# A change to a kernel

A Trainium2 kernel in raw Bass. Each change is traced through the code before it is run; then its result is given, and at the end why.

## The inputs

From the reference program:

~~~python
kernel_name = 'mk_perceiver_d2_seqx_r2_98d705'
~~~

The reference program's inputs, by name, type and shape:

~~~text
x: float32 [4, 128, 512]
ctx_1024: float32 [4, 2048, 512]
mask_1x1xSxS2_bk0: bool [1, 1, 128, 2048]
L0_xattn_Wq: float32 [512, 512]
L0_xattn_bq: float32 [512]
L0_xattn_Wk: float32 [512, 512]
L0_xattn_bk: float32 [512]
L0_xattn_Wv: float32 [512, 512]
L0_xattn_bv: float32 [512]
L0_xattn_Wo: float32 [512, 512]
L0_xattn_bo: float32 [512]
L0_attn_w_attn: float32 [512, 2056]
L0_attn_w_proj: float32 [1024, 512]
L0_attn_ln_w: float32 [64]
L0_ffn_rw1: float32 [512, 2048]
L0_ffn_rb1: float32 [2048]
L0_ffn_rw2: float32 [2048, 8]
L0_ffn_rb2: float32 [8]
L0_ffn_w1: float32 [8, 512, 2048]
L0_ffn_b1: float32 [8, 2048]
L0_ffn_w2: float32 [8, 2048, 512]
L0_ffn_b2: float32 [8, 512]
L1_xattn_Wq: float32 [512, 512]
L1_xattn_bq: float32 [512]
L1_xattn_Wk: float32 [512, 512]
L1_xattn_bk: float32 [512]
L1_xattn_Wv: float32 [512, 512]
L1_xattn_bv: float32 [512]
L1_xattn_Wo: float32 [512, 512]
L1_xattn_bo: float32 [512]
L1_xattn_gamma: float32 [512]
L1_xattn_beta: float32 [512]
L1_attn_ln_w: float32 [512]
L1_attn_ln_b: float32 [512]
L1_attn_tmk: float32 [512]
L1_attn_tmv: float32 [512]
L1_attn_tmr: float32 [512]
L1_attn_decay_w: float32 [512]
L1_attn_Wk: float32 [512, 512]
L1_attn_Wv: float32 [512, 512]
L1_attn_Wr: float32 [512, 512]
L1_attn_Wo: float32 [512, 512]
L1_ffn_router_w: float32 [512, 8]
L1_ffn_router_b: float32 [8]
L1_ffn_we_gate: float32 [8, 512, 512]
L1_ffn_we_up: float32 [8, 512, 512]
L1_ffn_we_down: float32 [8, 512, 512]
~~~

## The kernel

This version passes the check below. Parts that the changes do not touch are left out, as marked.

~~~python
from contextlib import ExitStack
import numpy as np
import concourse.bass as bass
from concourse import mybir
from concourse.alu_op_type import AluOpType as ALU
ACT = mybir.ActivationFunctionType
AX = mybir.AxisListType
F32 = mybir.dt.float32
F32R = mybir.dt.float32r
U8 = mybir.dt.uint8
U32 = mybir.dt.uint32
P = 128
D = 512
C = D // P
NB = 4
# ... lines 16 to 22 left out
QH, KVH, RD = 16, 8, 64
NE = 8
# ... lines 25 to 27 left out
class Mem:
# ... lines 29 to 32 left out
    def sb(self, name, shape, dt=F32):
        return self.ctx.enter_context(self.nc.sbuf_tensor(f"{self.stage}_{name}", shape, dt))
# ... lines 35 to 41 left out
class Steps:
    def __init__(self, engine, sem, turn=0, per_turn=0):
        self.engine, self.sem, self.base, self.n = engine, sem, turn * per_turn, 0
    def then(self, ins):
        self.mark(ins)
        self.engine.wait_ge(self.sem, self.base + self.n)
    def mark(self, ins):
        ins.then_inc(self.sem, 1)
        self.n += 1
    def wait(self):
        self.engine.wait_ge(self.sem, self.base + self.n)
def f32(ap):
    return ap.bitcast(F32)
# ... lines 55 to 58 left out
def keep_busy(pe, k, bank, n):
    for _ in range(2 * n):
        pe.matmul(bank[:, 0:2 * P], k["warm"][:, 0:P], k["warm"][:], start=True, stop=True)
# ... lines 62 to 79 left out
def finish_rows(nc, dve, k, squared, n, twice=False):
# ... lines 81 to 112 left out
def stage_cross(nc, k, name, t, L, x, x_in, mask, norm, prefetch):
# ... lines 114 to 121 left out
    LAG = 2
# ... lines 123 to 127 left out
    with ExitStack() as ctx:
# ... lines 129 to 163 left out
        var_done, std_done, xn_done, x_turned, xT_done = (sem(s) for s in ("var", "std", "xn_done", "x_turned", "xT_done"))
# ... lines 165 to 172 left out
        ps = k["ps"]
        S, TB, OB, KV = ps[0:4], ps[4:6], ps[6], ps[7]
# ... lines 175 to 184 left out
        if norm:
            gamma_row, beta_row = spare[:, 2, :], spare[:, 3, :]
            y = (spare[:, 0, :], spare[:, 1, :], spare[:, 3, :], pr[:, 0, 0, :])
            yvar, ystd, summed, squared = (sem(s) for s in ("yvar", "ystd", "summed", "squared"))
        with nc.Block() as block:
# ... lines 190 to 278 left out
            def _(pe):
# ... lines 280 to 294 left out
                def project_v(g, n):
# ... lines 296 to 302 left out
                    to = TB[at] if at < LAG else KV
# ... lines 304 to 454 left out
            def _(dve):
# ... lines 456 to 475 left out
                def normalise():
                    dve.wait_ge(std_done, 1)
                    s.then(nc.vector.reciprocal(rstd[:], std[:]))
                    for b in range(NB):
                        nc.vector.tensor_scalar(xn[:, b, :], x[:, b, :], row_mv[:, b, 0:1], rstd[:, b:b + 1],
                                                ALU.subtract, ALU.mult).then_inc(xn_done, 1)
                def keep_xT():
                    for c in (2, 3):
                        dve.wait_ge(x_turned, c + 1)
                        nc.vector.tensor_copy(xT[:, c, :], S[c][:]).then_inc(xT_done, 1)
                def hide():
                    dve.wait_ge(m_in, 16)
                    s.then(nc.vector.reduce_max(many[:], mraw, AX.X))
                    nc.vector.tensor_scalar(manyr, k["ones"][:], many[:, 0:1], None, ALU.mult).then_inc(any_done, 1)
                    dve.wait_ge(wv_cut, C)
                    nc.vector.tensor_scalar(hidden, mraw, 1.0, -NEG, ALU.subtract, ALU.mult).then_inc(hidden_done, 1)
                def keep_q(c):
# ... lines 493 to 495 left out
                    if masked:
# ... lines 497 to 499 left out
                        s.wait()
                    s.then(nc.vector.tensor_copy(qhi[:, c, :], qf[:, c, :]))
                    nc.vector.tensor_tensor(qlo[:, c, :], qf[:, c, :], f32(qhi[:, c, :]), ALU.subtract).then_inc(q_done, 1)
# ... lines 503 to 524 left out
                def keep_output(u):
# ... lines 526 to 532 left out
                    to = acc[:, b % 2, :] if i == 0 else part[:, i % 2, :]
                    dve.wait_ge(o_turned, u + 1)
                    nc.vector.tensor_copy(to[:, o * P:(o + 1) * P], OB[:, P:2 * P]).then_inc(oc_done, 1)
                def join_block(u):
# ... lines 537 to 540 left out
                    nc.vector.tensor_tensor(new.rearrange("p (h d) -> p h d", h=HPT), OB[:, P:2 * P].rearrange("p (h d) -> p h d", h=HPT),
                                            wn[:, 1, o * HPT:(o + 1) * HPT].unsqueeze(2).to_broadcast([P, HPT, HD]), ALU.mult).then_inc(oc_done, 1)
# ... lines 543 to 545 left out
                def fold_max(g):
                    b, i = g // NCH, g % NCH
                    dve.wait_ge(max_done, HPT * C * (g + 1))
                    s.wait()
                    old = nmax[:, b % 2, 0, :] if i == 1 else low_run[:, (i - 1) % 2, :]
                    new, here = low_run[:, i % 2, :], nmax[:, b % 2, i, :]
                    s.then(nc.vector.tensor_tensor(new, old, here, ALU.min))
                    after(dve, wt_done, 3 * b + i - 1)
                    nc.vector.tensor_tensor(gap[:, 0, :], new, old, ALU.subtract).then_inc(gap_done, 1)
                    nc.vector.tensor_tensor(gap[:, 1, :], new, here, ALU.subtract).then_inc(gap_done, 1)
# ... lines 556 to 651 left out
                if norm:
                    measure_out(2)
                    s.wait()
# ... lines 655 to 657 left out
                    s.wait()
# ... lines 659 to 667 left out
            def _(act):
# ... lines 669 to 695 left out
                def keep_xT():
                    for c in (0, 1):
                        act.wait_ge(x_turned, c + 1)
                        nc.scalar.copy(xT[:, c, :], S[c][:]).then_inc(xT_done, 1)
                def high_k(g, o):
                    act.wait_ge(k_made, C * g + o + 1)
                    nc.scalar.activation(khi[:, g % 2, o, :], KV[:], ACT.Identity, bias=bk_col[:, o:o + 1]).then_inc(khi_done, 1)
# ... lines 703 to 714 left out
                def exponent(u, h):
# ... lines 716 to 721 left out
                    nc.scalar.activation(pr[:, u % 2, h, :], S[h][:], ACT.Exp, bias=nmax[:, b % 2, i, at:at + 1],
                                         scale=-1.0 if masked else 1.0,
# ... lines 724 to 737 left out
                def keep_a(b, half):
                    act.wait_ge(a_turned, 2 * b + half + 1)
                    after(act, out_made, b)
                    for c in (0, 1):
                        at = 2 * half + c
                        src = TB[half][:, c * P:(c + 1) * P] if b == NB - 1 else OB[:, (2 + c) * P:(3 + c) * P]
                        nc.scalar.activation(aT[:, at, :], src, ACT.Identity, bias=bv_col[:, at:at + 1]).then_inc(aT_done, 1)
# ... lines 745 to 801 left out
def stage_retention(nc, k, t, x, x_out, slots, prefetch):
# ... lines 803 to 806 left out
    with ExitStack() as ctx:
# ... lines 808 to 837 left out
        S = {}
# ... lines 839 to 844 left out
        ps, ps2 = k["ps"], k["ps2"]
# ... lines 846 to 849 left out
        with nc.Block() as block:
            @block.sync
            def _(sp):
# ... lines 853 to 867 left out
                if x_out is not None:
                    for b in range(NB):
                        sp.wait_ge(S["res"], b + 1)
                        sp.dma_start(x_out[b], x[:, b, :]).then_inc(S["stored"], 16)
                    sp.wait_ge(S["stored"], 16 * NB)
# ... lines 873 to 884 left out
            def _(pe):
# ... lines 886 to 946 left out
                def numerators(b):
                    for i in range(4):
                        pe.wait_ge(S["squared"], 4 * b + (i + 1 if b == NB - 1 else 4))
# ... lines 950 to 1002 left out
            def _(act):
# ... lines 1004 to 1019 left out
                def gates(b):
                    act.wait_ge(S["gate_in"], b + 1)
                    nc.scalar.activation(gate[:, 2, :], gate[:, 1, :], ACT.Exp, scale=-1.0).then_inc(S["e_gate"], 1)
# ... lines 1023 to 1029 left out
                def decays(b):
                    for i in range(2):
                        act.wait_ge(S["decay_made"], 2 * b + i + 1)
                        nc.scalar.activation(decay[:, i * 4:(i + 1) * 4, :].rearrange("p h s -> p (h s)"), ps[6 + i][:],
                                             ACT.Exp, scale=0.5).then_inc(S["decay_exp"], 1)
                def magnitudes(b):
                    for r in range(2):
                        act.wait_ge(S["scores"], 2 * b + r + 1)
                        nc.scalar.activation(s_abs[:, r * KVH:(r + 1) * KVH, :], ps2[r][:].rearrange("p (h s) -> p h s", s=P), ACT.Abs,
                                             scale=float(RD) ** -0.5).then_inc(S["abs"], 1)
                def squares(b):
                    act.wait_ge(S["r_ready"], b + 1)
                    nc.scalar.square(s_abs[:], u[:]).then_inc(S["squared"], 4)
# ... lines 1043 to 1048 left out
                def last_squares():
                    for i in range(4):
# ... lines 1051 to 1054 left out
                        last.then_inc(S["squared"], 1)
# ... lines 1056 to 1058 left out
                def weigh_output(half):
                    act.wait_ge(S["wp_in"], 16)
                    act.wait_ge(S["lnw_in"], 16 * (P // RD))
                    for c in range(half * C, (half + 1) * C):
                        nc.scalar.activation(wp[:, c, :], wp[:, c, :], ACT.Identity, scale=lnw[:, 0:1]).then_inc(S["wp_done"], 1)
# ... lines 1064 to 1118 left out
            def _(dve):
                s = Steps(dve, S["lstep"])
                def normalise(b):
                    nc.vector.tensor_scalar(xn[:, b, :], x[:, b, :], mv[:, b, 0:1], rstd[:, b:b + 1],
                                            ALU.subtract, ALU.mult).then_inc(S["xn"], 1)
# ... lines 1124 to 1136 left out
                def cut_decay(b):
# ... lines 1138 to 1141 left out
                    nc.vector.tensor_tensor(cut[:], later[:].unsqueeze(1).to_broadcast([P, KVH, P]),
                                            gate[:, 5, :].unsqueeze(2).to_broadcast([P, KVH, P]), ALU.mult).then_inc(S["cut"], 1)
                def rotate_first():
# ... lines 1145 to 1150 left out
                    s.wait()
# ... lines 1152 to 1157 left out
                    s.wait()
                    halves = [tile[:, QH:ROT].rearrange("p (r j) d -> p r j d", r=2) for tile in (qkr, qks)]
                    nc.vector.tensor_tensor(kr[:].rearrange("p (j r) d -> p r j d", r=2), halves[0], halves[1], ALU.add).then_inc(S["rotated"], 1)
                def rotate(b):
                    dve.wait_ge(S["proj_read"], b * NPJ + 2)
                    turn_pairs(slice(0, QH))
                    s.wait()
# ... lines 1165 to 1173 left out
                    s.wait()
# ... lines 1175 to 1178 left out
                    s.wait()
# ... lines 1180 to 1183 left out
                    nc.vector.tensor_tensor(cut[:], later[:].unsqueeze(1).to_broadcast([P, KVH, P]),
                                            gate[:, 5, :].unsqueeze(2).to_broadcast([P, KVH, P]), ALU.mult).then_inc(S["cut"], 1)
                def weigh(b):
                    dve.wait_ge(S["decay_exp"], 2 * b + 2)
                    s.then(nc.vector.tensor_tensor(decay[:], decay[:], causal[:].unsqueeze(1).to_broadcast([P, KVH, P]), ALU.mult))
                    for r in range(2):
# ... lines 1190 to 1194 left out
                        if b == NB - 1:
                            half = slice(r * KVH, (r + 1) * KVH)
                            s.wait()
                            s.then(nc.vector.tensor_reduce(um[:, half], u[:, half, :], AX.X, ALU.max))
                            nc.vector.reciprocal(ru[:, half], um[:, half]).then_inc(S["r_ready"], 1)
                    if b < NB - 1:
                        s.wait()
# ... lines 1202 to 1205 left out
                def standardise(b, at, n):
# ... lines 1207 to 1213 left out
                    s.wait()
# ... lines 1215 to 1217 left out
                    for i, four, num in groups:
                        nc.vector.tensor_tensor(yc[:, four, :], num[:, :, 0:RD],
                                                col[:, 2, four].unsqueeze(2).to_broadcast([P, 4, RD]), ALU.subtract).then_inc(S["num_read"], 1)
# ... lines 1221 to 1226 left out
                def scale(b, at, n):
# ... lines 1228 to 1271 left out
def stage_experts(nc, k, name, t, x, x_out, xg, od, layer, prefetch, second):
    HT = HID // P if layer == 0 else C
    GR = HT // C
    MORE = (2 * TOK - 1) // P
    NT = NE + MORE
    NG = NT * GR
    RW = 7 if layer == 0 else 4
    first = layer == 0
# ... lines 1280 to 1297 left out
    with ExitStack() as ctx:
        m = Mem(nc, ctx, name, k["spent"])
        big = m.sb("big", [P, C * HID] if first else [P, (NT - 1) * D])
        rows_in = big[:, 0:(NT - 1) * D].rearrange("p (i d) -> p i d", i=NT - 1)
# ... lines 1302 to 1310 left out
        xThi, xTlo = m.sb("xThi", [P, 2, C * P], F32R), m.sb("xTlo", [P, 2, C * P], F32R)
        hc, act_h = xT[:, 0:2, :], xT[:, 2:4, :]
        hhi, hlo = m.sb("hhi", [P, 2, C * P], F32R), m.sb("hlo", [P, 2, C * P], F32R)
        def xT_hi(c):
            return (xThi if c < 2 else xTlo)[:, c % 2, :]
        def xT_lo(c):
            return (hhi if c < 2 else hlo)[:, c % 2, :]
# ... lines 1318 to 1320 left out
        if first:
# ... lines 1322 to 1326 left out
            b1, b1_more = m.sb("b1", [P, NE * HT]), m.sb("b1_more", [P, MORE, HT])
            b2, weT = m.sb("b2", [NE, D]), xn[0:NE, 3, :]
            we2, we = m.sb("we2", [P, NB, 2, NE]), m.sb("we", [P, NB, NE])
        else:
            raw = own_places
        RT = HT if first else C
        rw2, rw2_wide = m.sb("rw2", [P, RT, NE]), ob[:, 1, 0:RT * HD].rearrange("p (j e) -> p j e", j=RT)
        rb2, fold = m.sb("rb2", [P, NE]), m.sb("fold", [P, NE])
        part = ob[:, 0, :]
# ... lines 1336 to 1350 stand in the diff
        number, first_slot, more_slot = m.sb("number", [P, NE]), m.sb("first_slot", [P, NE]), m.sb("more_slot", [P, NE])
        full, tile_no = m.sb("full", [P, NE, 3]), m.sb("tile_no", [P, MORE, NE])
        before = m.sb("before", [P, P])
        chosen, taken, seen = m.sb("chosen", [P, NB, 2, NE]), m.sb("taken", [P, NB, NE]), m.sb("seen", [P, NB + 1, NE])
        pair = m.sb("pair", [P, NE])
        over, extra, extra_end = m.sb("over", [P, NE, 3]), m.sb("extra", [P, NE]), m.sb("extra_end", [P, NE])
        extra_at, jump = m.sb("extra_at", [P, NE]), m.sb("jump", [P, NE])
        slot, slot2, slot3 = m.sb("slot", [P, NB, NE]), m.sb("slot2", [P, NB, NE]), m.sb("slot3", [P, NB, NE])
        slot_of, slot_f, slot_i = m.sb("slot_of", [P, NB, 2, NE]), m.sb("slot_f", [P, NB, 2]), m.sb("slot_i", [P, NB * 2], U32)
        owner, owner_f, owner_i = m.sb("owner", [P, MORE, NE]), m.sb("owner_f", [P, MORE]), m.sb("owner_i", [P, MORE], U32)
# ... lines 1361 to 1367 stand in the diff
        hi_done, lo_done = [m.sem(f"hi{i}") for i in range(KINDS)], [m.sem(f"lo{i}") for i in range(KINDS)]
        x_turned, xhi_done, xlo_done = m.sem("x_turned"), m.sem("xhi"), m.sem("xlo")
        hid_made, up_made, kept, h_turned, silu_done = (m.sem(n) for n in ("hid", "up", "kept", "h_turned", "silu"))
        hhi_done, hlo_done, out_made, out_kept = (m.sem(n) for n in ("hhi", "hlo", "out_made", "out_kept"))
        od_done = [m.sem(f"od{i}") for i in range(2)]
        back_in = [m.sem(f"back{i}") for i in range(NB)]
        RWN = 48 if first else 32
        CHUNK = ((1, 3), (3, 7), (7, 11), (11, NT)) if first else ((2, 4), (4, 7), (7, 11), (11, NT))
        ps = k["ps"]
        HB, TB, OB, XB = ps[0:2], ps[2:4], ps[4:6], ps[6]
# ... lines 1378 to 1380 left out
        with nc.Block() as block:
            @block.sync
            def _(sp):
# ... lines 1384 to 1414 left out
                def load_rows(i):
                    a, b = CHUNK[i]
                    sp.dma_start(rows_in[:, a - 1:b - 1, :], xg[a * P:b * P, :].rearrange("(i p) d -> p i d", p=P)).then_inc(xg_in[i], 16)
                def load_owners():
                    sp.wait_ge(s_["owners"], 1)
                    for i in range(MORE):
                        owners[NE + i] = sp.value_load(owner_i[0:1, i:i + 1], min_val=0, max_val=NE - 1)
                        if first:
                            sp.dma_start(b1_more[:, i, :], t["L0_ffn_b1"][:, bass.ds(owners[NE + i] * HT, HT)]).then_inc(s_["b1_more"], 16)
# ... lines 1424 to 1444 left out
                if x_out is not None:
                    for b in range(NB):
                        sp.wait_ge(s_["out"], b + 1)
                        sp.dma_start(x_out[b], x[:, b, :]).then_inc(s_["stored"], 16)
                    sp.wait_ge(s_["stored"], 16 * NB)
            @block.gpsimd
            def _(pool):
# ... lines 1452 to 1467 left out
                for b in range(NB):
                    pool.wait_ge(s_["xn_hi"], b + 1)
                    nc.gpsimd.tensor_tensor(xn_lo[:, b, :], xn[:, b, :], f32(xn_hi[:, b, :]), ALU.subtract).then_inc(s_["xn_lo"], 1)
# ... lines 1471 to 1482 left out
            def _(pe):
# ... lines 1484 to 1502 left out
                def to_logits(rows, g, n):
                    if first:
                        pe.wait_ge(s_["h_read"], C * (g + 1))
                    for q in range(C):
                        if not first and q < 2:
                            pe.wait_ge(s_["xT"], q + 1)
                        elif not first:
                            pe.wait_ge(s_["xT_late"], q - 1)
# ... lines 1511 to 1525 left out
                keep_busy(pe, k, ps[4], 3)
# ... lines 1527 to 1529 left out
                    last = pe.matmul(ps[7][:, b * NE:(b + 1) * NE], part[:, b * P:(b + 1) * P], fold[:], start=True, stop=True)
                last.then_inc(s_["logits"], 1)
                keep_busy(pe, k, ps[4], 12 if first else 8)
                pe.wait_ge(s_["cut"], 9)
                pe.wait_ge(s_["taken"], 1)
                pe.matmul(ps[6][:, 0:NB * NE], before[:], taken[:].rearrange("p b e -> p (b e)"), start=True, stop=False)
# ... lines 1536 to 1542 stand in the diff
                            last = pe.matmul(to[:, c * P:(c + 1) * P], rows[:, b, c * P:(c + 1) * P], taker[:, b, :],
                                             start=(b == 0 and c == 0), stop=(b == NB - 1), skip_group_check=True)
                    return last
                def place_first():
                    for b in range(NB):
                        pe.wait_ge(s_["here"], b + 1)
                        pe.wait_ge(s_["xn_lo"], b + 1)
                        last = place(0, here, b)
# ... lines 1551 to 1558 stand in the diff
                    pe.wait_ge(s_["we"], 1)
                    pe.wait_ge(s_["late_kept"], LATE)
                    for b in range(NB):
                        last = pe.transpose(ps[7][0:NE, b * P:(b + 1) * P], we[:, b, :], k["ident"][:])
                    last.then_inc(s_["we_turned"], 1)
                def turn_late(l):
                    pe.wait_ge(s_["late_made"], l + 1)
# ... lines 1566 to 1568 left out
                def join_late(l):
                    pe.wait_ge(out_kept, EARLY + l + 1)
                    if l == 0:
                        pe.wait_ge(s_["late_kept"], LATE)
                        pe.wait_ge(xlo_done, NT)
                        if first:
                            pe.wait_ge(s_["b_in"], 32)
                            pe.wait_ge(s_["weT"], 1)
                    for b in range(NB):
                        if first and l == 0:
                            pe.matmul(JB[b][:], weT[:, b * P:(b + 1) * P], b2[:], start=True, stop=False)
                        last = pe.matmul(JB[b][:], late_T[:, l, b * P:(b + 1) * P], ob[:, (EARLY + l) % 2, :],
                                         start=(l == 0 and not first), stop=(l == LATE - 1))
                        if l == LATE - 1:
                            last.then_inc(s_["y_made"], 1)
                def turn_x(i):
                    for c, (a, b) in enumerate(CHUNK):
                        if i == a:
                            pe.wait_ge(xg_in[c], 16)
                    after(pe, xlo_done, i)
                    for c in range(C):
                        last = pe.transpose(XB[:, c * P:(c + 1) * P], rows_in[:, i - 1, c * P:(c + 1) * P], k["ident"][:])
                    last.then_inc(x_turned, 1)
                def expand(bank, kind, g):
# ... lines 1593 to 1595 left out
                    pe.wait_ge(xlo_done, i + 1)
# ... lines 1597 to 1601 left out
                def turn_h(g):
# ... lines 1603 to 1607 left out
                    to = TB[g % 2] if first else TB[0]
# ... lines 1609 to 1674 left out
            def _(act):
# ... lines 1676 to 1681 left out
                def high_x(i):
                    act.wait_ge(x_turned, i + 1)
                    if first:
                        after(act, hid_made, GR * (i - 1))
                    else:
                        after(act, up_made, i - 1)
                    nc.scalar.copy(xThi[:, i % 2, :], XB[:]).then_inc(xhi_done, 1)
                def keep_late(l):
                    act.wait_ge(s_["late_turned"], l + 1)
                    act.wait_ge(s_["scattered"], 16 * 2 * NB)
                    act.wait_ge(x_turned, 1 if first else 2)
# ... lines 1693 to 1697 left out
                def high_rows():
                    for b in range(NB):
                        act.wait_ge(s_["xn"], b + 1)
                        nc.scalar.copy(xn_hi[:, b, :], xn[:, b, :]).then_inc(s_["xn_hi"], 1)
# ... lines 1702 to 1708 left out
                if first:
# ... lines 1710 to 1715 left out
                    for j in range(HT):
                        act.wait_ge(s_["h_made"], j + 1)
                        nc.scalar.activation(hr[:, j, :], ps[4 + j % 2][:], ACT.Silu, bias=rb1[:, j:j + 1]) \
# ... lines 1719 to 1725 left out
                else:
                    high_rows()
                    for c in (2, 3):
                        act.wait_ge(s_["turned"], c + 1)
                        nc.scalar.copy(xT[:, c, :], ps[c][:]).then_inc(s_["xT_late"], 1)
                    high(0, 0)
# ... lines 1732 to 1745 stand in the diff
                        for i, to in enumerate((late_of, late_2nd)):
                            nc.scalar.activation(to[:, :, b * P:(b + 1) * P], in_late[:], ACT.Abs, bias=low_slot[:, b, i:i + 1]) \
                                .then_inc(s_["late_apart"], 1)
                def late_shares():
                    act.wait_ge(s_["late_apart"], 2 * NB)
                    act.wait_ge(s_["low_prob"], 1)
                    for b in range(NB):
# ... lines 1753 to 1767 stand in the diff
                        if g < NG:
                            act.wait_ge(hid_made, g + 1)
                            after(act, h_turned, g - 1)
                            nc.scalar.copy(hc[:, g % 2, :], HB[g % 2][:]).then_inc(kept, 1)
                        if 1 <= g <= NG:
                            j = g - 1
                            act.wait_ge(h_turned, j + 1)
                            after(act, hlo_done, j - 1)
                            if j == NE * GR:
                                act.wait_ge(s_["b1_more"], 16 * MORE)
                            i, q = j // GR, (j % GR) * C
                            for r in range(C):
                                bias = b1[:, i * HT + q + r:i * HT + q + r + 1] if i < NE else \
                                    b1_more[:, i - NE, q + r:q + r + 1]
                                last = nc.scalar.activation(act_h[:, j % 2, r * P:(r + 1) * P], TB[j % 2][:, r * P:(r + 1) * P],
                                                            ACT.Silu, bias=bias)
# ... lines 1784 to 1786 left out
                        if g % GR == 2 and g // GR + 1 < NT:
                            high_x(g // GR + 1)
# ... lines 1789 to 1795 left out
                    for n, i in enumerate((1, 0)):
# ... lines 1797 to 1833 left out
            def _(dve):
# ... lines 1835 to 1837 left out
                for b in range(NB):
                    nc.vector.tensor_scalar(xn[:, b, :], x[:, b, :], mv[:, b, 0:1], rstd[:, b:b + 1],
                                            ALU.subtract, ALU.mult).then_inc(s_["xn"], 1)
# ... lines 1841 to 1847 left out
                for c in range(C):
                    if first:
                        dve.wait_ge(s_["xThi"], c + 1)
                        nc.vector.tensor_tensor(xT_lo(c), ps[c][:], f32(xT_hi(c)), ALU.subtract).then_inc(s_["xT"], 1)
# ... lines 1852 to 1854 left out
                def low(kind, g):
                    n = place[kind, g]
                    dve.wait_ge(hi_done[kind], g + 1)
                    nc.vector.tensor_tensor(wlo[kind][:, g % 2, :], raw[n % RW], f32(whi[kind][:, g % 2, :]), ALU.subtract).then_inc(lo_done[kind], 1)
# ... lines 1859 to 1870 left out
                s.then(nc.vector.tensor_tensor(logit[:], ps[7][:, 0:NB * NE].rearrange("p (b e) -> p b e", b=NB),
                                               rb2[:].unsqueeze(1).to_broadcast([P, NB, NE]), ALU.add))
                for b in range(NB):
                    s.mark(nc.vector.max(best[:, b, :], logit[:, b, :]))
                s.wait()
                for b in range(NB):
                    s.mark(nc.vector.max_index(bidx[:, b, :], best[:, b, :], logit[:, b, :]))
                nc.vector.tensor_tensor(gap[:], best[:, :, 1], best[:, :, 0], ALU.subtract).then_inc(s_["gap"], 1)
                s.wait()
                s.then(nc.vector.tensor_copy(bidf[:], bidx[:]))
                dve.wait_ge(s_["cut"], 9)
                s.then(nc.vector.tensor_tensor(chosen[:], number[:].unsqueeze(1).unsqueeze(1).to_broadcast([P, NB, 2, NE]),
                                               bidf[:, :, 0:2].unsqueeze(3).to_broadcast([P, NB, 2, NE]), ALU.is_equal))
                nc.vector.tensor_tensor(taken[:], chosen[:, :, 0, :], chosen[:, :, 1, :], ALU.add).then_inc(s_["taken"], 1)
                dve.wait_ge(s_["taken"], 1)
                s.mark(nc.vector.tensor_copy(seen[:, 1, :], taken[:, 0, :]))
                s.mark(nc.vector.tensor_tensor(pair[:], taken[:, 2, :], taken[:, 3, :], ALU.add))
                s.then(nc.vector.tensor_tensor(seen[:, 2, :], taken[:, 0, :], taken[:, 1, :], ALU.add))
# ... lines 1889 to 1919 stand in the diff
                dve.wait_ge(s_["e2"], 1)
                s.then(nc.vector.tensor_scalar_add(e1[:], e2[:], 1.0))
                s.then(nc.vector.reciprocal(prob[:, :, 0], e1[:]))
                s.then(nc.vector.tensor_tensor(prob[:, :, 1], e2[:], prob[:, :, 0], ALU.mult))
                def weigh_pairs():
                    if first:
                        s.then(nc.vector.tensor_tensor(we2[:], chosen[:], prob[:].unsqueeze(3).to_broadcast([P, NB, 2, NE]), ALU.mult))
                        nc.vector.tensor_tensor(we[:], we2[:, :, 0, :], we2[:, :, 1, :], ALU.add).then_inc(s_["we"], 1)
                    s.then(nc.vector.tensor_scalar(kept_f[:], slot_f[:], float(EARLY * P), None, ALU.is_lt))
                    s.mark(nc.vector.tensor_tensor(kept_prob[:], kept_f[:], prob[:], ALU.mult))
                    s.then(nc.vector.tensor_tensor(back_f[:], kept_f[:], slot_f[:], ALU.mult))
                    nc.vector.tensor_copy(back_i[:], back_f[:].rearrange("p b k -> p (b k)")).then_inc(s_["probs"], 1)
                def keep_weights():
                    if first:
                        dve.wait_ge(s_["we_turned"], 1)
                        dve.wait_ge(s_["scattered"], 16 * 2 * NB)
                        dve.wait_ge(x_turned, 1)
                        nc.vector.tensor_copy(weT, ps[7][0:NE, :]).then_inc(s_["weT"], 1)
                def low_x(i):
                    if i < (1 if first else 2):
                        dve.wait_ge(x_turned, i + 1)
                        last = nc.vector.tensor_copy(xTlo[:, i % 2, :], XLO[i][:])
                    else:
                        dve.wait_ge(xhi_done, i + 1)
                        last = nc.vector.tensor_tensor(xTlo[:, i % 2, :], XB[:], f32(xThi[:, i % 2, :]), ALU.subtract)
                    last.then_inc(xlo_done, 1)
# ... lines 1946 to 1949 left out
                def low_ahead():
                    for n, i in enumerate((1, 0)):
                        dve.wait_ge(hid_made, NG - 1 + n)
                        dve.wait_ge(k["ahead"]["hi"], n + 1)
                        nc.vector.tensor_tensor(k["home"][1][:, n, :], k["land"][i][:], f32(k["home"][0][:, n, :]), ALU.subtract) \
# ... lines 1955 to 1958 left out
                        s.then(nc.vector.scalar_tensor_tensor(out=x[:, b, :], in0=back[:, 2 * b + i, :], scalar=kept_prob[:, b, i:i + 1],
                                                              in1=x[:, b, :], op0=ALU.mult, op1=ALU.add))
                def add_late():
                    dve.wait_ge(s_["late_near"], 2 * NB)
                    for l in range(LATE):
                        nc.vector.tensor_tensor(late_of[:, l, :], late_of[:, l, :], late_2nd[:, l, :], ALU.add).then_inc(s_["late_made"], 1)
# ... lines 1965 to 1978 stand in the diff
                if first:
                    for g in range(NG + 2):
                        if g == GR + 1:
                            keep_weights()
                        if g % GR == 2 and g // GR + 1 < NT:
                            low_x(g // GR + 1)
                        if 1 <= g <= NG:
# ... lines 1986 to 1990 left out
                            nc.vector.tensor_tensor(hlo[:, j % 2, :], act_h[:, j % 2, :], f32(hhi[:, j % 2, :]), ALU.subtract) \
# ... lines 1992 to 2002 left out
                else:
                    for g in range(NG + 1):
                        if g >= 1:
                            dve.wait_ge(hhi_done, g)
                            nc.vector.tensor_tensor(hlo[:, (g - 1) % 2, :], TB[0][:], f32(hhi[:, (g - 1) % 2, :]), ALU.subtract) \
# ... lines 2008 to 2023 left out
                for b in range(NB):
                    if not first:
                        add_back(b)
                    dve.wait_ge(s_["y_made"], b + 1)
# ... lines 2028 to 2033 left out
def stage_rwkv(nc, k, t, x, x_out):
    KINDS = 3
    with ExitStack() as ctx:
# ... lines 2037 to 2057 left out
        s_ = {n: m.sem(n) for n in ("c_in", "dstep", "std", "zn", "turned", "zT", "decay", "rise", "blend", "hi", "lo",
                                    "whi", "wlo", "v_made", "vT", "k_made", "kv", "state", "shi", "slo", "r_made", "r", "o_made",
                                    "rate", "done", "stored", "grown", "xz", "summed", "squared")}
        w_in = [m.sem(f"w_in{i}") for i in range(KINDS + 1)]
        ps = k["ps"]
        with nc.Block() as block:
            @block.sync
            def _(sp):
# ... lines 2066 to 2072 left out
                if x_out is not None:
                    sp.wait_ge(s_["done"], NB)
                    sp.dma_start(x_out.rearrange("b p d -> p b d"), x[:]).then_inc(s_["stored"], 16)
                    sp.wait_ge(s_["stored"], 16)
            @block.gpsimd
            def _(pool):
# ... lines 2079 to 2081 left out
                nc.gpsimd.tensor_copy(rate[:], decay[:].unsqueeze(2).to_broadcast([P, C, P])).then_inc(s_["rate"], 1)
            @block.tensor
            def _(pe):
# ... lines 2085 to 2094 left out
                for i, (made, banks) in enumerate((("v_made", ps[4:8]), ("k_made", ps[0:4]))):
                    pe.wait_ge(s_["wlo"], i + 1)
                    for c in range(C):
# ... lines 2098 to 2103 left out
                        for o in range(C):
                            last = pe.matmul(banks[o][:], whi[i][:, c, o * P:(o + 1) * P], flat(lo[i], c),
                                             start=False, stop=(c == C - 1))
                            if c == C - 1:
                                last.then_inc(s_[made], 1)
# ... lines 2109 to 2126 left out
            def _(act):
# ... lines 2128 to 2141 left out
                for c in range(C):
                    act.wait_ge(s_["turned"], c + 1)
                    nc.scalar.activation(zT[:, c, :, 1:P + 1], ps[c][:].rearrange("p (b t) -> p b t", b=NB), ACT.Identity,
                                         bias=cols[:, 1, c:c + 1], scale=cols[:, 0, c:c + 1]).then_inc(s_["zT"], 1)
# ... lines 2146 to 2158 left out
                for b in range(NB):
                    nc.scalar.activation(z[:, b, :], x[:, b, :], ACT.Identity, bias=shift[:, b:b + 1],
                                         scale=grow[:, b:b + 1]).then_inc(s_["xz"], 1)
# ... lines 2162 to 2171 left out
            def _(dve):
                s = Steps(dve, s_["dstep"])
                def low_weights(i):
                    dve.wait_ge(s_["whi"], i + 1)
                    nc.vector.tensor_tensor(wlo[i][:], raw[i % 2], f32(whi[i][:]), ALU.subtract).then_inc(s_["wlo"], 1)
# ... lines 2177 to 2181 left out
                def low(i, c):
                    dve.wait_ge(s_["hi"], C * i + c + 1)
                    nc.vector.tensor_tensor(lo[i][:, c], blend[:, c % 2], f32(hi[i][:, c]), ALU.subtract).then_inc(s_["lo"], 1)
                dve.wait_ge(s_["std"], 1)
                s.then(nc.vector.reciprocal(rstd[:], std[:]))
                for b in range(NB):
                    nc.vector.tensor_scalar(zn[:, b, :], x[:, b, :], mv[:, b, 0:1], rstd[:, 1, b:b + 1],
                                            ALU.subtract, ALU.mult).then_inc(s_["zn"], 1)
# ... lines 2190 to 2194 left out
                def climb(c):
                    dve.wait_ge(s_["zT"], c + 1)
                    nc.vector.tensor_tensor(rise[:, c], zT[:, c, :, 1:P + 1], zT[:, c, :, 0:P], ALU.subtract).then_inc(s_["rise"], 1)
# ... lines 2198 to 2231 left out
def build(nc, t, out, stages=99):
# ... lines 2233 to 2236 left out
    with ExitStack() as ctx:
        k = {
            "ident": ctx.enter_context(nc.sbuf_tensor("ident", [P, P], F32)),
            "ones": ctx.enter_context(nc.sbuf_tensor("ones", [P, P], F32)),
            "warm": ctx.enter_context(nc.sbuf_tensor("warm", [P, 2 * P], F32R)),
            "stats": ctx.enter_context(nc.sbuf_tensor("row_stats", [P, NB, 6], F32)),
            "mv": ctx.enter_context(nc.sbuf_tensor("row_mv", [P, NB, 2], F32)),
            "ve": ctx.enter_context(nc.sbuf_tensor("row_ve", [P, 2, NB], F32)),
            "low_mean": ctx.enter_context(nc.sbuf_tensor("low_mean", [P, NB], F32)),
            "row_var": ctx.enter_context(nc.sbuf_tensor("row_var", [P, NB], F32)),
            "home": [ctx.enter_context(nc.sbuf_tensor(n, [P, 2, C * D], F32R)) for n in ("home_hi", "home_lo")],
            "land": [ctx.enter_context(nc.sbuf_tensor(f"land{i}", [P, C * D], F32)) for i in range(2)],
# ... lines 2249 to 2252 left out
            "root": ctx.enter_context(nc.sbuf_tensor("root", [P, 1], F32)),
# ... lines 2254 to 2331 left out
~~~

## The check

Each version is built for the chip and then run in the instruction-level simulator with its race detector on. The run must end, and the outputs must be finite and agree with the reference within bounds. A version can fail by a data race, a semaphore race, a deadlock, NaN or inf, wrong values, a read of memory that it has not written, or a refusal by the build. The simulator fills memory that was never written with NaN and refuses most reads of bytes that still belong to an earlier tile.

## Change 1, to the kernel above

~~~diff
--- before.py
+++ after.py
@@ -1336,15 +1336,14 @@
         here = hlo[:, 0, :].rearrange("p (b t) -> p b t", b=NB)
         xn_hi, xn_lo = (tile[KINDS - 1][:, 1, :].rearrange("p (b d) -> p b d", b=NB) for tile in (whi, wlo))
         XLO = (ps_of[4], ps_of[5])
-        next_1st, next_2nd = rows_in[:, 6, :], rows_in[:, 7, :]
         here_next = hlo[:, 1, :].rearrange("p (b t) -> p b t", b=NB)
         late_of, late_2nd = rows_in[:, 9:9 + LATE, :], rows_in[:, 9 + LATE:9 + 2 * LATE, :]
         late_T = xn[:, 0:LATE, :]
         in_tile, in_late = m.sb("in_tile", [P, P]), m.sb("in_late", [P, LATE, P])
         kept_f, back_f, back_i = m.sb("kept_f", [P, NB, 2]), m.sb("back_f", [P, NB, 2]), m.sb("back_i", [P, NB * 2], U32)
         kept_prob = m.sb("kept_prob", [P, NB, 2])
-        low_slot, low_next, low_prob = (m.sb(n, [P, NB, 2]) for n in ("low_slot", "low_next", "low_prob"))
-        logit = m.sb("logit", [P, NB, NE])
+        low_slot, turn, low_prob = (m.sb(n, [P, NB, 2]) for n in ("low_slot", "turn", "low_prob"))
+        logit, rank = m.sb("logit", [P, NB, NE]), m.sb("rank", [P, NB, NE])
         best, bidx, bidf = m.sb("best", [P, NB, 8]), m.sb("bidx", [P, NB, 8], U32), m.sb("bidf", [P, NB, 8])
         gap, e2, e1 = m.sb("gap", [P, NB]), m.sb("e2", [P, NB]), m.sb("e1", [P, NB])
         prob = m.sb("prob", [P, NB, 2])
@@ -1361,7 +1360,7 @@
         raw_in = [m.sem(f"raw{i}") for i in range(RW)]
         s_ = {n: m.sem(n) for n in ("rw_in", "b_in", "wide", "folds", "xThi", "here", "late_made", "probs", "late_turned", "late_kept", "dstep", "std", "xn", "turned", "xT", "h_made", "h_read", "logits_made",
                                     "logits_kept", "logits", "gap", "e2", "filled", "cut", "taken", "seen", "ranked", "slots", "owners", "scattered",
-                                    "we", "we_turned", "weT", "y_made", "y_added", "b1_more", "out", "stored", "summed", "squared", "low_slots", "apart", "near", "next", "late_apart", "low_prob", "late_near", "xn_hi", "xn_lo", "xT_late")}
+                                    "we", "we_turned", "weT", "y_made", "y_added", "b1_more", "out", "stored", "summed", "squared", "low_slots", "next", "late_apart", "low_prob", "late_near", "xn_hi", "xn_lo", "xT_late")}
         xg_in = [m.sem(f"xg{i}") for i in range(4)]
         r1_in = [m.sem(f"r1_in{i}") for i in range(GR)]
         rhi_done, rlo_done = m.sem("rhi"), m.sem("rlo")
@@ -1536,7 +1535,7 @@
                 pe.wait_ge(s_["seen"], 2)
                 pe.matmul(ps[6][:, 0:NB * NE], k["ones"][:], seen[:, 0:NB, :].rearrange("p b e -> p (b e)"), start=False, stop=True)
                 pe.matmul(ps[5][:, 0:NE], k["ones"][:], seen[:, NB, :], start=True, stop=True).then_inc(s_["ranked"], 1)
-                keep_busy(pe, k, ps[4], 12)
+                keep_busy(pe, k, ps[4], 2)
                 def place(i, taker, b):
                     for to, rows in ((XB, xn_hi), (XLO[i], xn_lo)):
                         for c in range(C):
@@ -1551,8 +1550,8 @@
                     last.then_inc(x_turned, 1)
                 def place_next():
                     pe.wait_ge(xhi_done, 1)
-                    pe.wait_ge(s_["next"], 1)
                     for b in range(NB):
+                        pe.wait_ge(s_["next"], b + 1)
                         last = place(1, here_next, b)
                     last.then_inc(x_turned, 1)
                 def turn_weights():
@@ -1732,14 +1731,6 @@
                     high(1, 0)
                 act.wait_ge(s_["gap"], 1)
                 nc.scalar.activation(e2[:], gap[:], ACT.Exp).then_inc(s_["e2"], 1)
-                def near_next():
-                    act.wait_ge(s_["low_slots"], 1)
-                    for i, to in enumerate((next_1st, next_2nd)):
-                        for b in range(NB):
-                            nc.scalar.activation(to[:, b * P:(b + 1) * P], in_tile[:], ACT.Abs, bias=low_next[:, b, i:i + 1]).then_inc(s_["apart"], 1)
-                    act.wait_ge(s_["apart"], 2 * NB)
-                    for to in (next_1st, next_2nd):
-                        nc.scalar.activation(to, to, ACT.Relu, bias=k["ones"][:, 0:1], scale=-1.0).then_inc(s_["near"], 1)
                 def late_distances():
                     act.wait_ge(s_["low_slots"], 1)
                     for b in range(NB):
@@ -1753,15 +1744,9 @@
                         for i, to in enumerate((late_of, late_2nd)):
                             nc.scalar.activation(to[:, :, b * P:(b + 1) * P], to[:, :, b * P:(b + 1) * P], ACT.Relu,
                                                  bias=prob[:, b, i:i + 1], scale=low_prob[:, b, i:i + 1]).then_inc(s_["late_near"], 1)
-                if first:
-                    late_distances()
-                    high_x(0)
-                    late_shares()
-                else:
-                    near_next()
-                    high_x(0)
-                    late_distances()
-                    late_shares()
+                high_x(0)
+                late_distances()
+                late_shares()
                 if first:
                     act.wait_ge(s_["b_in"], 32)
                     for g in range(NG + 2):
@@ -1889,31 +1874,33 @@
                 nc.vector.tensor_tensor(seen[:, 3, :], seen[:, 2, :], taken[:, 2, :], ALU.add).then_inc(s_["seen"], 1)
                 nc.vector.tensor_tensor(seen[:, 4, :], seen[:, 2, :], pair[:], ALU.add).then_inc(s_["seen"], 1)
                 dve.wait_ge(s_["ranked"], 1)
-                rank, count = ps[6][:, 0:NB * NE].rearrange("p (b e) -> p b e", b=NB), ps[5][:, 0:NE]
-                s.mark(nc.vector.tensor_tensor(slot[:], rank, first_slot[:].unsqueeze(1).to_broadcast([P, NB, NE]), ALU.add))
+                count = ps[5][:, 0:NE]
+                def pick(to, e, made):
+                    for b in range(NB):
+                        nc.vector.tensor_scalar(to[:, b, :], in_tile[:], turn[:, b, e:e + 1], -1.0, ALU.subtract, ALU.is_equal).then_inc(made, 1)
+                s.then(nc.vector.tensor_copy(rank[:], ps[6][:, 0:NB * NE].rearrange("p (b e) -> p b e", b=NB)))
+                s.then(nc.vector.scalar_tensor_tensor(out=turn[:], in0=rank[:, :, 0:2], scalar=1.0, in1=taken[:, :, 0:2],
+                                                      op0=ALU.add, op1=ALU.mult))
+                pick(here, 0, s_["here"])
+                s.mark(nc.vector.tensor_tensor(slot[:], rank[:], first_slot[:].unsqueeze(1).to_broadcast([P, NB, NE]), ALU.add))
                 s.then(nc.vector.tensor_tensor(over[:], count.unsqueeze(2).to_broadcast([P, NE, 3]), full[:], ALU.is_gt))
                 s.then(nc.vector.tensor_reduce(extra[:], over[:], AX.X, ALU.add))
                 s.then(nc.vector.tensor_tensor_scan(extra_end[:], k["ones"][:, 0:NE], extra[:], 0.0, ALU.mult, ALU.add))
                 s.then(nc.vector.tensor_tensor(extra_at[:], extra_end[:], extra[:], ALU.subtract))
                 s.then(nc.vector.scalar_tensor_tensor(out=jump[:], in0=extra_at[:], scalar=float(P), in1=more_slot[:],
                                                       op0=ALU.mult, op1=ALU.add))
-                s.then(nc.vector.scalar_tensor_tensor(out=slot2[:], in0=rank, scalar=float(P),
+                s.then(nc.vector.scalar_tensor_tensor(out=slot2[:], in0=rank[:], scalar=float(P),
                                                       in1=jump[:].unsqueeze(1).to_broadcast([P, NB, NE]),
                                                       op0=ALU.is_ge, op1=ALU.mult))
                 s.then(nc.vector.tensor_tensor(slot3[:], slot[:], slot2[:], ALU.add))
                 s.then(nc.vector.tensor_tensor(slot_of[:], chosen[:], slot3[:].unsqueeze(2).to_broadcast([P, NB, 2, NE]), ALU.mult))
                 s.then(nc.vector.tensor_reduce(slot_f[:], slot_of[:], AX.X, ALU.add))
                 nc.vector.tensor_copy(slot_i[:], slot_f[:].rearrange("p b k -> p (b k)")).then_inc(s_["slots"], 1)
+                nc.vector.tensor_scalar(low_slot[:], slot_f[:], -1.0, None, ALU.mult).then_inc(s_["low_slots"], 1)
+                dve.wait_ge(x_turned, 1)
+                nc.vector.tensor_copy(xTlo[:, 0, :], XLO[0][:]).then_inc(xlo_done, 1)
                 if not first:
-                    s.mark(nc.vector.tensor_scalar(low_next[:], slot_f[:], -1.0, float(P), ALU.mult, ALU.add))
-                nc.vector.tensor_scalar(low_slot[:], slot_f[:], -1.0, None, ALU.mult).then_inc(s_["low_slots"], 1)
-                for two in ((0, 1), (2, 3)):
-                    for b in two:
-                        s.mark(nc.vector.tensor_scalar(here[:, b, :], in_tile[:], slot_f[:, b, 0:1], None, ALU.is_equal))
-                    s.wait()
-                    for b in two:
-                        nc.vector.scalar_tensor_tensor(out=here[:, b, :], in0=in_tile[:], scalar=slot_f[:, b, 1:2], in1=f32(here[:, b, :]),
-                                                       op0=ALU.is_equal, op1=ALU.add).then_inc(s_["here"], 1)
+                    pick(here_next, 1, s_["next"])
                 s.then(nc.vector.tensor_tensor(owner[:], extra_end[:].unsqueeze(1).to_broadcast([P, MORE, NE]), tile_no[:], ALU.is_le))
                 s.then(nc.vector.tensor_reduce(owner_f[:], owner[:], AX.X, ALU.add))
                 nc.vector.tensor_scalar(owner_i[:], owner_f[:], float(NE - 1), None, ALU.min).then_inc(s_["owners"], 1)
@@ -1965,14 +1952,10 @@
                 nc.vector.tensor_scalar(low_prob[:], prob[:], -1.0, None, ALU.mult).then_inc(s_["low_prob"], 1)
                 if first:
                     weigh_pairs()
-                    low_x(0)
                     add_late()
                     low(1, 0)
                 else:
                     low(0, 0)
-                    low_x(0)
-                    dve.wait_ge(s_["near"], 2)
-                    nc.vector.tensor_tensor(hlo[:, 1, :], next_1st, next_2nd, ALU.add).then_inc(s_["next"], 1)
                     low(1, 0)
                     weigh_pairs()
                     add_late()
~~~

### Trace

1. Hunks in order.
 - Allocations: `next_1st`/`next_2nd` (views of `rows_in` rows 6, 7) go. `low_next` becomes `turn` [P,4,2], and `rank` [P,4,8] is a new SBUF tile.
 - Semaphores: `apart` and `near` go.
 - PE: `keep_busy` on ps[4] drops from 12 to 2, and `place_next` waits for `next` at b+1.
 - ACT: `near_next` goes, and both layers run `high_x(0)`, `late_distances`, `late_shares`.
 - DVE: `rank` is copied out of ps[6], `turn` is formed, `pick` writes `here` (hlo[:,0]) and later `here_next` (hlo[:,1]). The XLO[0] copy to xTlo[:,0] moves ahead of the owners, and the two `low_x(0)` calls and the old `next` sum go.

2. Does `here` keep its meaning? Before, it was one where `in_tile` equals one of a token's two slots, both taken against tile 0. Now `turn` = (rank+1)*taken for experts 0 and 1, and `pick` forms (in_tile − turn) == −1. With taken 1 and rank 0, turn is 1 and column 0 matches. With rank 127, turn is 128 and column 127 matches. With rank 128, turn is 129 and no column matches, as for a token sent to an extra tile. With taken 0, turn is 0 and in_tile − 0 = −1 never holds for columns 0..127.

3. Is rank zero-based, and is tile 0 expert 0? The fills of `first_slot`, `before` and `in_tile` are left out. `scalar=float(P)` with `ALU.is_ge` moves exactly ranks of 128 and up, so 128 ranks (0..127) stay in an expert's own tile. `load_rows` takes tile a from `xg[a * P:b * P, :]`, and `i if i < NE` in the bias makes tile i expert i. The old `low_next` = P − slot_f for tile 1 agrees. Expert 1 rank 0 therefore had slot 128 and matched column 0, which `pick(here_next, 1, ...)` gives too. All integers are small, at most 513, so fp32 compares are exact.

4. Operands. `turn` reads `rank[:, :, 0:2]` and `taken[:, :, 0:2]`, both [P,4,2] in SBUF from partition 0, with out of the same shape. `pick` takes a [P,1] fp32 pointer and an immediate −1.0; the Trainium skill says an immediate is fp32 whatever the dtype of the other scalar, so the mixed pair is sound. The output goes to an F32R tile as the earlier `here` did. The copy into `rank` has one PSUM input.

5. Same-engine order on DVE. The copy is `s.then`, `turn` is `s.then`, so each has completed before its reader. `taken` was waited for by `dve.wait_ge(s_["taken"], 1)`. `slot` is `s.mark`, and `over`'s `s.then` waits for both. `slot2` uses `rank[:]`, completed long before. `low_slot` reads `slot_f` after the reduce's `s.then`. `in_tile` was already read by DVE behind `dve.wait_ge(s_["cut"], 9)` with no later printed wait on its writer, and that wait is still ahead.

6. PSUM: XB is ps[6], the bank that held the rank. Could `place_first` overwrite rank while DVE still needs it? PE waits for `here` at 1. The first `pick` follows the completed copy out of ps[6], and every later use reads SBUF. The old code needed all of the slot arithmetic first; the new copy supplies the same protection.

7. `count` is still in ps[5] when PE starts place(0). Place 0 writes XB and XLO[0] = `ps_of[4]`; place 1 writes `ps_of[5]`. The definition of `ps_of` is left out; taken as the same numbering, place 1 writes bank 5 only after `next` reaches 1. DVE issues that increment after `over`, whose `s.then` completed. No overlap on bank 5 from place 1. `keep_busy` writes ps[4] from PE too, ahead of place(0), and matmuls complete in order.

8. Moved copy: `dve.wait_ge(x_turned, 1)` and then XLO[0] to xTlo[:,0]. In the first layer xTlo served as xT_hi(2..3) for the router; those PE reads precede `logits`, hence all of this. ACT reads XB in bank 6 at that time, another bank. `place_next` rewrites XB only after `xhi_done` 1, and it leaves bank 4 alone. `xlo_done` still gets one increment for tile 0, since both old `low_x(0)` calls are gone; tile 1 onward has its own calls.

9. Deadlock test of the earlier `x_turned` wait. PE needs `here` 1..4 (already issued), `xn_lo` 1..4 (Pool from `xn_hi`, from ACT). ACT's `high_rows` call is printed ahead of the gap wait for the second layer; for the first it is in left-out lines. Can PE hold something before `place_first` that needs later DVE work? `turn_late` needs `late_made`, `turn_weights` needs `late_kept`, `expand` needs `xlo_done`; in the old order `late_made` and `xlo_done` came after DVE's own `x_turned` wait, and `keep_late` waits for x_turned. Those could not precede `place_first` before, so they do not now.

10. ACT: `high_x(0)` waits for x_turned 1; its `after` counts are negative for i = 0. `e2` is issued ahead of it, and DVE waits for `e2` only later. `late_distances` needs `low_slots`, which DVE issues before blocking. `place_next` needs `xhi_done` 1 and `next` 1..4, which DVE issues after its copy. The chain runs forward.

11. `here_next` in hlo[:,1] is written earlier than before. Its old users are router reads at most, finished before `logits`. The next overwrite by `hlo[:, (g-1) % 2]` for g = 2 follows `hhi_done` 2, downstream of tile 1's placement. PE reads slice b only after `next` reaches b+1, in DVE order.

12. Removed waits: `apart` and `near` guarded only the removed buffers on printed lines. Any left-out load wait on `next` at 1 is still met, and rows 6 and 7 now have no early user. Space grows by 128 bytes a partition for `rank`; the total cannot be formed.

13. Forecast: no fault found. The riskiest access is PE's early write into ps[6] beside the rank, closed by `s.then(nc.vector.tensor_copy(rank[:], ...))` before the first `here`. What remains is left-out placement and space, so a pass is expected.

Verdict before the run: it passes the check (chance of passing: 87 in 100).

### Result

The version passed the check.

## Why change 1 passed

A near version failed with a data race:

~~~text
PsumBankConflict: PSUM bank conflict (core 0): PE WRITE(bank6) and the earlier DVE READ(bank6) both use PSUM bank 6, partitions 0-31, and nothing orders them: the earlier instruction is DVE instruction #1156 and engine PE is only synchronized with DVE instructions through #1152.
Prior Instruction I-14597 : DVE TensorTensor out=[dt.float32@moe0_slot_set:[[32, 128], [1, 32]]] in=[dt.float32@bank6_set:[[512, 128], [1, 32]], dt.float32@moe0_first_slot_set:[[8, 128], [0, 4], [1, 8]]] op=AluOpType.add  update:S[moe0_dstep]++1
[cut]
~~~

From that version to this one:

~~~diff
--- before.py
+++ after.py
@@ -1344,5 +1344,5 @@
         kept_prob = m.sb("kept_prob", [P, NB, 2])
         low_slot, turn, low_prob = (m.sb(n, [P, NB, 2]) for n in ("low_slot", "turn", "low_prob"))
-        logit = m.sb("logit", [P, NB, NE])
+        logit, rank = m.sb("logit", [P, NB, NE]), m.sb("rank", [P, NB, NE])
         best, bidx, bidf = m.sb("best", [P, NB, 8]), m.sb("bidx", [P, NB, 8], U32), m.sb("bidf", [P, NB, 8])
         gap, e2, e1 = m.sb("gap", [P, NB]), m.sb("e2", [P, NB]), m.sb("e1", [P, NB])
@@ -1875,12 +1875,13 @@
                 nc.vector.tensor_tensor(seen[:, 4, :], seen[:, 2, :], pair[:], ALU.add).then_inc(s_["seen"], 1)
                 dve.wait_ge(s_["ranked"], 1)
-                rank, count = ps[6][:, 0:NB * NE].rearrange("p (b e) -> p b e", b=NB), ps[5][:, 0:NE]
+                count = ps[5][:, 0:NE]
                 def pick(to, e, made):
                     for b in range(NB):
                         nc.vector.tensor_scalar(to[:, b, :], in_tile[:], turn[:, b, e:e + 1], -1.0, ALU.subtract, ALU.is_equal).then_inc(made, 1)
+                s.then(nc.vector.tensor_copy(rank[:], ps[6][:, 0:NB * NE].rearrange("p (b e) -> p b e", b=NB)))
                 s.then(nc.vector.scalar_tensor_tensor(out=turn[:], in0=rank[:, :, 0:2], scalar=1.0, in1=taken[:, :, 0:2],
                                                       op0=ALU.add, op1=ALU.mult))
                 pick(here, 0, s_["here"])
-                s.mark(nc.vector.tensor_tensor(slot[:], rank, first_slot[:].unsqueeze(1).to_broadcast([P, NB, NE]), ALU.add))
+                s.mark(nc.vector.tensor_tensor(slot[:], rank[:], first_slot[:].unsqueeze(1).to_broadcast([P, NB, NE]), ALU.add))
                 s.then(nc.vector.tensor_tensor(over[:], count.unsqueeze(2).to_broadcast([P, NE, 3]), full[:], ALU.is_gt))
                 s.then(nc.vector.tensor_reduce(extra[:], over[:], AX.X, ALU.add))
@@ -1889,5 +1890,5 @@
                 s.then(nc.vector.scalar_tensor_tensor(out=jump[:], in0=extra_at[:], scalar=float(P), in1=more_slot[:],
                                                       op0=ALU.mult, op1=ALU.add))
-                s.then(nc.vector.scalar_tensor_tensor(out=slot2[:], in0=rank, scalar=float(P),
+                s.then(nc.vector.scalar_tensor_tensor(out=slot2[:], in0=rank[:], scalar=float(P),
                                                       in1=jump[:].unsqueeze(1).to_broadcast([P, NB, NE]),
                                                       op0=ALU.is_ge, op1=ALU.mult))
~~~

The early hand-off of bank 6 is where this could most easily break. The rank arrives in `ps[6]`, which is also `XB`, and `place` writes `XB` once PE passes `pe.wait_ge(s_["here"], b + 1)`. The change moves the `here` increments ahead of the slot arithmetic.

What keeps it right is `s.then(nc.vector.tensor_copy(rank[:], ps[6]...))`. `Steps.then` marks the copy and makes DVE wait for it, so it has completed before `turn` and the first `pick`. Both later users, `slot` and `slot2`, read the SBUF tile `rank[:]`.

In the near version `rank` was a view of `ps[6]`. `turn` was still completed before the picks, but `slot` came after them. The message names the pair: the DVE TensorTensor that reads bank6 and `first_slot` into `slot` is #1156, while PE is synchronized only through #1152. Four picks followed by `slot` fit those ids if #1152 is the first pick. `slot2` read the same view later.

In the kernel before the change, `here` was incremented only after both reads had completed.

The deciding rule comes from the message and from the Trainium skill's PSUM page: two engines on one bank and quadrant must be ordered.

The trace in hindsight. Step 6 decided it: it asked whether `place_first` could overwrite the rank and closed that with the completed copy and the SBUF reads after it. The near version's conflict shows the hazard was real. Steps 3, 7, 9 and 11 leaned on left-out lines: the fills of `first_slot`, `before` and `in_tile`, the meaning of `ps_of`, the first layer's `high_rows` call, and the earlier users of hlo[:,1]. Step 12 could not total the space. The pass settles these doubts for the simulator: slot meaning, waits and space all held. A run on a chip is not run.

To carry over. When a change signals another engine earlier than before, and that engine then overwrites a PSUM bank, list every later read of that bank on the signalling engine. Each must complete before the increment that lets the overwrite go ahead, or read an SBUF copy instead.
